# A change to a kernel

A Trainium2 kernel in raw Bass. Each change is traced through the code before it is run; then its result is given, and at the end why.

## The kernel

This version passes the check below. Parts that the changes do not touch are left out, as marked.

~~~python
from contextlib import ExitStack
import concourse.bass as bass
from concourse import mybir
F32 = mybir.dt.float32
BF16 = mybir.dt.bfloat16
I32 = mybir.dt.int32
U32 = mybir.dt.uint32
U8 = mybir.dt.uint8
ALU = mybir.AluOpType
ACT = mybir.ActivationFunctionType
AX = mybir.AxisListType
P = 128
B, S, D = 64, 64, 128
T = B * S
NT = T // P
H16, DH = 16, 8
HALF = H16 // 2
# ... lines 18 to 32 left out
class Core:
    def __init__(self, nc, ctx):
        self.nc, self.ctx = nc, ctx
        sb = self.sb
# ... lines 37 to 39 left out
        self.rstd = sb("rstd", [P, NT])
        self.nmr = sb("nmr", [P, NT])
        self.ctxT = sb("ctxT", [P, T])
# ... lines 43 to 48 stand in the diff
            self.tables[layer, "out"] = nc.dram_tensor(f"{layer}_rows_out", (top * T, D), F32).ap()
    def sb(self, name, shape, dt=F32):
        return self.ctx.enter_context(self.nc.sbuf_tensor(name, shape, dt))
class Phase:
# ... lines 53 to 63 left out
    def sb(self, name, shape, dt=F32):
        return self.ctx.enter_context(self.nc.sbuf_tensor(f"{self.name}_{name}", shape, dt, side=self.side))
    def ps(self, name, shape, dt=F32):
        return self.psum.enter_context(self.nc.psum_tensor(f"{self.name}_{name}", shape, dt, side=self.side))
    def sem(self, name):
        self.sems.append(self.nc.alloc_semaphore(f"{self.name}_{name}"))
        return self.sems[-1]
class Part(Phase):
    def __init__(self, phase, name, side):
        self.nc, self.name, self.sems, self.side = phase.nc, name, phase.sems, side
        self.ctx = phase.ctx.enter_context(ExitStack())
        self.psum = self.ctx.enter_context(ExitStack())
    def release_psum(self):
        self.psum.close()
    def release(self):
        self.ctx.close()
class Programs:
    def __init__(self, sync, tensor, scalar, vector, gpsimd):
        self.sync, self.tensor, self.scalar, self.vector, self.gpsimd = sync, tensor, scalar, vector, gpsimd
def reused(eng, sem, value):
    if not isinstance(value, int) or value > 0:
        eng.wait_ge(sem, value)
def flat(ap):
    return ap.rearrange("b s d -> (b s) d")
def setup(nc, core, x_dram, ctx_dram, g_xattn, g_ffn):
    G = 4
    with Phase(nc, "setup") as ph:
# ... lines 91 to 93 left out
        x_in, g_in, ctx_in = ph.sem("x_in"), ph.sem("g_in"), [ph.sem("ctx_in0"), ph.sem("ctx_in1")]
        filled, ident_done = ph.sem("filled"), ph.sem("ident_done")
        turned_ready, ctxT_done = ph.sem("turned_ready"), ph.sem("ctxT_done")
        summed, gates_done = ph.sem("summed"), ph.sem("gates_done")
# ... lines 98 to 111 left out
        def _(pool):
            pool.memset(core.ident[:, :], 0.0).then_inc(filled, 1)
            pool.memset(core.ones[:, :], 1.0).then_inc(filled, 1)
            pool.wait_ge(filled, 2)
# ... lines 116 to 128 left out
        def _(act):
            act.wait_ge(g_in, 32)
            nc.scalar.activation(core.gates[:, :], g_raw[:, :], ACT.Tanh).then_inc(gates_done, 1)
# ... lines 132 to 140 left out
def statistics(nc, ph, core, name=""):
# ... lines 142 to 146 left out
    stepped, nmr_ready = ph.sem(f"{name}stepped"), ph.sem(f"{name}nmr_ready")
    def on_vector(dve):
        V = nc.vector
        at, done = slice(0, NT), 0
        even, odd = core.bn[:, at, 1], core.bn[:, at, 4]
        V.tensor_tensor(gap[:, at], even, odd, ALU.subtract).then_inc(stepped, 1)
# ... lines 153 to 155 left out
        V.scalar_tensor_tensor(out=gap[:, at], in0=gap[:, at], scalar=0.25, in1=gap[:, at], op0=ALU.mult, op1=ALU.mult).then_inc(stepped, 1)
# ... lines 157 to 171 left out
        V.scalar_tensor_tensor(out=core.nmr[:, at], in0=core.mean[:, at], scalar=-1.0, in1=core.rstd[:, at], op0=ALU.mult, op1=ALU.mult
                               ).then_inc(nmr_ready, 1)
        dve.wait_ge(nmr_ready, 1)
    return on_vector, nmr_ready
def attention16_programs(nc, core, ph, gate, w_dram, b_dram, neg_steps, side=None, fills=(), routing=None, added=None):
# ... lines 177 to 183 left out
    shift = ph.sb("shift", [P, D])
# ... lines 185 to 200 left out
    neg = ph.sb("neg", [P, NT, S])
# ... lines 202 to 206 left out
    ps_o, ps_oT, ps_y = ps_b[:, 0:18 * HALF], ps_b[:, 2 * P:3 * P], ps_b[:, 3 * P:4 * P]
# ... lines 208 to 216 left out
    s = {n: ph.sem(n) for n in names}
# ... lines 218 to 223 left out
    if routing is not None:
        r, wg_dram, cap, route_gate = routing
        router = Router(nc, ph, core, r, wg_dram, cap, cap=cap)
        own_filled = ph.sem("own_filled")
# ... lines 228 to 230 left out
    for table in fills:
# ... lines 232 to 238 left out
    def sync(sp, between=None):
        for k in range(4):
            sp.dma_start(w[:, k, :], w_dram[k]).then_inc(s["w_in"], 16)
        for k in range(3):
            sp.dma_start(bias[:, k:k + 1], b_dram[k].rearrange("(r a) -> r a", a=1)).then_inc(s["b_in"], 16)
        sp.dma_start(bo[:, :], b_dram[3].rearrange("(a r) -> a r", a=1).broadcast_to([P, D])).then_inc(s["b_in"], 16)
        neg_dma(sp)
        if routing is not None:
            router.load(sp)
        if side is not None:
            side_tiles = side.rearrange("(n b) q (g h) k -> n (b q) g (h k)", b=2, g=G)
        for t in range(NT):
            if t == SIDE and between is not None:
                between(sp)
            if side is not None:
                reused(sp, s["masked"], t - SIDE + 1)
                sp.dma_start(side_buf[:, t % SIDE, :, :], side_tiles[t, :, :, :]).then_inc(s[f"side_in{t % SIDE}"], 16)
            if 2 <= t < 2 + len(fill_parts):
                part, width = fill_parts[t - 2]
                sp.wait_ge(s["fill_ready"], 2)
                sp.wait_ge(s["masked"], t - 1)
                if routing is not None and t - 2 < own_parts:
                    sp.dma_start(part, fill_rows[:, :, 0:width]).then_inc(own_filled, 16)
                else:
                    sp.dma_start(part, fill_rows[:, :, 0:width]).then_inc(s["tables_filled"], 16)
        sp.wait_ge(s["tables_filled"], 16 * (len(fill_parts) - (own_parts if routing is not None else 0)))
    def gpsimd(pool):
        pool.memset(which[:, :], 1.0).then_inc(s["filled"], 1)
        pool.memset(vbd[:, :, :, :, :, :], 0.0).then_inc(s["filled"], 1)
# ... lines 268 to 298 left out
            pool.tensor_tensor(core.x[:, t, :], core.x[:, t, :], shift[:, :], ALU.add).then_inc(s["x_shifted"], 1)
# ... lines 300 to 329 left out
            nc.tensor.transpose(ps_x, xn[:, t % 2, :], core.ident[:, :]).then_inc(s["xnT_ps"], 1)
# ... lines 331 to 470 left out
    def vector(dve):
        V = nc.vector
# ... lines 473 to 477 left out
        dve.wait_ge(s["w_in"], 64)
# ... lines 479 to 482 left out
        V.tensor_tensor(shift[:, :], ps_y, bo[:, :], ALU.add).then_inc(s["shift_ready"], 1)
        dve.wait_ge(s["which_ready"], 2)
        V.tensor_reduce(own[:, :], which[:, :].rearrange("p (g h) -> p h g", g=G), AX.X, ALU.add).then_inc(s["own_ready"], 1)
        dve.wait_ge(s["shift_ready"], 1)
        V.tensor_scalar(shift[:, :], shift[:, :], core.gates[:, gate:gate + 1], None, ALU.mult).then_inc(s["shift_gated"], 1)
# ... lines 488 to 498 left out
        def masked(t):
# ... lines 500 to 503 left out
            if side is None:
                V.tensor_tensor(s1[:, :, :].rearrange("p g (h k) -> p g h k", k=S), scored.rearrange("p g (h k) -> p g h k", k=S),
                                neg[:, t, :].unsqueeze(1).unsqueeze(1).broadcast_to([P, G, HG, S]), ALU.add).then_inc(s["masked"], 1)
# ... lines 507 to 524 left out
        def outputs(t):
# ... lines 526 to 532 left out
            V.tensor_tensor(o[:, :].rearrange("p (h d) -> p h d", d=DH), o_ps[:, :, 0:DH],
                            rden[:, :].unsqueeze(2).broadcast_to([P, H16, DH]), ALU.mult).then_inc(s["o_ready"], 1)
        def residual(t):
            if not is_tile(t):
                return
            dve.wait_ge(s["x_shifted"], t + 1)
# ... lines 539 to 572 left out
    def psum_free(pe):
        for name in ("masked", "q_ready", "k_ready", "xnT_ready", "o_ready", "oT_ready", "x_ready"):
            pe.wait_ge(s[name], NT)
        pe.wait_ge(s["v_ready"], 2 * NT)
        pe.wait_ge(s["pT_ready"], 2 * NT)
        if routing is not None:
            for name in ("turned_ready", "lg_read", "pos_read"):
                pe.wait_ge(router.s[name], NT // 4)
    return Programs(sync, tensor, scalar, vector, gpsimd), psum_free, router.scattered if routing is not None else None
class LastCombine:
    GROUP = 4
    NG = NT // GROUP
    def __init__(self, nc, core, ph, r, out, earlier):
        self.nc, self.core, self.r, self.out = nc, core, r, out
# ... lines 587 to 591 left out
        self.x_ready, self.stored = ph.sem("x_ready"), ph.sem("stored")
    def sync(self, sp):
        tiles = self.r.rows_out.rearrange("(k n p) d -> k p n d", k=2, p=P)
        for g in range(self.NG):
            at = slice(g * self.GROUP, (g + 1) * self.GROUP)
            for k in (1, 0):
                sp.dma_start(self.got[:, k, at, :], tiles[k, :, at, :]).then_inc(self.rows_arrived[g], 16)
        x_tiles = flat(self.out).rearrange("(n p) d -> p n d", p=P)
        for g in range(self.NG):
            at = slice(g * self.GROUP, (g + 1) * self.GROUP)
            sp.wait_ge(self.x_ready, (g + 1) * self.GROUP)
            sp.dma_start(x_tiles[:, at, :], self.core.x[:, at, :]).then_inc(self.stored, 16)
        sp.wait_ge(self.stored, 16 * self.NG)
# ... lines 605 to 614 left out
    def vector(self, dve):
        for t in range(NT):
            if t % self.GROUP == 0:
                dve.wait_ge(self.rows_arrived[t // self.GROUP], self.rows_base + 32)
            dve.wait_ge(self.added, self.added_base + t + 1)
            self.nc.vector.scalar_tensor_tensor(out=self.core.x[:, t, :], in0=self.got[:, 0, t, :], scalar=self.r.weight[:, 0, t:t + 1],
                                                in1=self.core.x[:, t, :], op0=ALU.mult, op1=ALU.add).then_inc(self.x_ready, 1)
def build(nc, a, out, stop):
    with ExitStack() as ctx:
        core = Core(nc, ctx)
        setup(nc, core, a["x"], a["ctx_1024"], a["g_xattn"], a["g_ffn"])
        def neg_of_mask(ph, neg, ready):
            raw = ph.sb("mask_raw", [P, NT, S], I32)
            mask_in = ph.sem("mask_in")
# ... lines 629 to 631 left out
            def vector(dve):
                dve.wait_ge(mask_in, 16)
                nc.vector.tensor_scalar(neg[:, :, :], raw[:, :, :], 0.0, MASKED, ALU.is_equal, ALU.mult).then_inc(ready, 1)
                dve.wait_ge(ready, 1)
# ... lines 636 to 639 left out
def neg_of_side(nc, a):
    def steps(ph, neg, ready):
        pad = ph.sb("pad", [P, NT, S], U8)
        side = ph.sb("side_mask", [P, S])
        neg_in = ph.sem("neg_in")
        halved = ph.sem("halved")
# ... lines 646 to 651 left out
        def vector(dve):
            dve.wait_ge(neg_in, 64)
            nc.vector.tensor_scalar(side[:, :], side[:, :], 0.5, None, ALU.mult).then_inc(halved, 1)
            dve.wait_ge(halved, 1)
            nc.vector.scalar_tensor_tensor(out=neg[:, :, :], in0=pad[:, :, :], scalar=MASKED / 2,
                                           in1=side[:, :].unsqueeze(1).broadcast_to([P, NT, S]),
                                           op0=ALU.mult, op1=ALU.add).then_inc(ready, 1)
            dve.wait_ge(ready, 1)
        return dma, vector
    return steps
def attentions_and_experts(nc, core, a, neg_of_mask):
    with Phase(nc, "l0f") as phase:
        r = Routing(phase, core, "l0", 1, 16)
        own = Part(phase, "l0a", "left")
        first, first_psum_free, rows_sent = attention16_programs(
            nc, core, own, 0, [a[f"L0_xattn_W{c}"] for c in "qkvo"], [a[f"L0_xattn_b{c}"] for c in "qkvo"], neg_of_mask,
            fills=[core.tables[k] for k in (("l0", "in"), ("l0", "out"), ("l3", "in"), ("l3", "out"))],
            routing=(r, a["L0_ffn_Wg"], T // 16, 4))
# ... lines 670 to 675 stand in the diff
        second, _, _ = attention16_programs(
            nc, core, Part(phase, "l1a", "left"), 1, [a[f"L1_xattn_W{c}"] for c in "qkvo"], [a[f"L1_xattn_b{c}"] for c in "qkvo"],
            neg_of_side(nc, a), side=a["fside_Bx16xSxS2_0"], added=added)
# ... lines 679 to 684 stand in the diff
                all_stored(sp)
                added.load_rows(sp)
            second.sync(sp, between=load_rows)
        @block.tensor
# ... lines 689 to 696 stand in the diff
            first.scalar(act)
            expert.scalar(act)
            second.scalar(act)
# ... lines 700 to 705 stand in the diff
        def _(pool):
            first.gpsimd(pool)
            expert.gpsimd(pool)
            second.gpsimd(pool)
class Routing:
    def __init__(self, ph, core, layer, top, experts):
        self.top, self.experts = top, experts
        self.rows_in, self.rows_out = core.tables[layer, "in"], core.tables[layer, "out"]
# ... lines 714 to 717 left out
class Router:
    QUAD = 4
    def __init__(self, nc, ph, core, r, wg_dram, stride, bg_dram=None, cap=None, clamp=None):
        self.nc, self.core, self.r = nc, core, r
        self.wg_dram, self.bg_dram, self.stride, self.cap, self.clamp = wg_dram, bg_dram, stride, cap, clamp
        E, top, Q = r.experts, r.top, self.QUAD
        sb = lambda name, shape, dt=F32: ph.sb(f"rt_{name}", shape, dt)
# ... lines 725 to 729 left out
        self.before, self.ones = sb("before", [P, P]), sb("ones", [P, P])
# ... lines 731 to 755 left out
        self.s = {n: ph.sem(f"rt_{n}") for n in names}
# ... lines 757 to 770 left out
    def prepare(self, pool):
        s, E, top = self.s, self.r.experts, self.r.top
        pool.memset(self.ones[:, :], 1.0).then_inc(s["consts"], 1)
# ... lines 774 to 778 left out
        if self.allots:
            pool.iota(self.starts_i[:, :], [[SLOTS, MORE_CHUNKS]], base=0, channel_multiplier=0).then_inc(s["filled"], 1)
# ... lines 781 to 789 left out
        if self.allots:
            pool.wait_ge(s["filled"], 1)
            pool.tensor_copy(self.starts[:, :], self.starts_i[:, :]).then_inc(s["filled"], 1)
# ... lines 793 to 797 left out
    def statistics(self, dve, q, summed):
        if not self.is_quad(q):
            return
        V, core, at = self.nc.vector, self.core, self.tiles(q)
# ... lines 802 to 804 left out
        V.tensor_tensor(gap, even, odd, ALU.subtract).then_inc(self.s["step"], 1)
# ... lines 806 to 808 left out
        V.scalar_tensor_tensor(out=gap, in0=gap, scalar=0.25, in1=gap, op0=ALU.mult, op1=ALU.mult).then_inc(self.s["step"], 1)
# ... lines 810 to 818 left out
        V.scalar_tensor_tensor(out=self.nmr[:, at], in0=mean, scalar=-0.5, in1=self.rstd[:, at], op0=ALU.mult, op1=ALU.mult
                               ).then_inc(self.s["stats_ready"], 1)
# ... lines 821 to 846 left out
        s, core, at = self.s, self.core, self.tiles(q)
# ... lines 848 to 902 left out
    def logits(self, pe, q, ps):
        if not self.is_quad(q):
            return
        E = self.r.experts
# ... lines 907 to 916 left out
        V, E, at, s = self.nc.vector, self.r.experts, self.tiles(q), self.s
# ... lines 918 to 933 left out
        V, E, at, s = self.nc.vector, self.r.experts, self.tiles(q), self.s
# ... lines 935 to 985 left out
    def spots(self, dve, q, ps):
        if not self.is_quad(q) or self.cap is None:
            return
        V, E, Q, s = self.nc.vector, self.r.experts, self.QUAD, self.s
        dve.wait_ge(s["pos_ps"], q + 1)
        pos = ps[:, 0:Q * E].rearrange("p (t e) -> p t e", e=E)
        self._step(dve, V.tensor_tensor(self.over[:, :, :], pos, self.over_tokens(self.full[:, :]), ALU.is_ge))
        V.scalar_tensor_tensor(out=self.spot[:, :, :], in0=self.over[:, :, :], scalar=NOWHERE, in1=pos, op0=ALU.mult, op1=ALU.add
                               ).then_inc(s["pos_read"], 1)
# ... lines 995 to 997 left out
        V, E, Q, at, s, top = self.nc.vector, self.r.experts, self.QUAD, self.tiles(q), self.s, self.r.top
# ... lines 999 to 1032 left out
        V, E, NC, s, r = self.nc.vector, self.r.experts, MORE_CHUNKS, self.s, self.r
# ... lines 1034 to 1072 left out
        V = self.nc.vector
# ... lines 1074 to 1080 left out
        V, w = self.nc.vector, self.r.weight
# ... lines 1082 to 1088 left out
def expert_programs(nc, core, ph, r, sets, inner, w1_dram, w2_dram, act_func, w3_dram=None, b1_dram=None, b2_dram=None, dynamic=False, earlier=None, rows_by_scalar=None):
    F = w1_dram.shape[2]
    FC = F // P
    A = CHUNK // P
# ... lines 1093 to 1108 left out
    ps_y = [ph.ps(f"ps_y{k}", [P, 512]) for k in range(A)]
# ... lines 1110 to 1145 left out
    def sync(sp, rows_ready=None, behind_first=None):
        def load_set(u, k):
            if not isinstance(u, int) or u > 0:
                passed(sp, "y_ready", u * STEP + (k + 1 - BUFS) * inner)
            e = u * BUFS + k
            if dynamic:
                at = r.chunk_expert[0:1, e:e + 1] if isinstance(e, int) else r.chunk_expert[0:1, bass.ts(e, 1)]
                e = sp.value_load(at, min_val=0, max_val=r.experts - 1)
            sp.dma_start(w1[:, k, :], w1_dram[e, :, :]).then_inc(sems[f"w_in{k}"], 16)
            if w3 is not None:
                sp.dma_start(w3[:, k, :], w3_dram[e, :, :]).then_inc(sems[f"w_in{k}"], 16)
            if b1 is not None:
                sp.dma_start(b1[:, k, :], b1_dram[e, :, :]).then_inc(sems[f"w_in{k}"], 16)
            if b2 is not None:
                sp.dma_start(b2[:, k, :], b2_dram[e, :, :].broadcast_to([P, D])).then_inc(sems[f"w_in{k}"], 16)
            sp.dma_start(w2[:, k, :, :], w2_tiles[e, :, :, :]).then_inc(sems[f"w_in{k}"], 16)
        def one(u, c):
            ahead = rows_ready is not None and isinstance(u, int) and u == 0
            if ahead and c == 0:
                for k in range(BUFS):
                    load_set(u, k)
                if rows_by_scalar is None:
                    rows_ready(sp)
            if not ahead and c % inner == 0:
                load_set(u, c // inner)
            if rows_by_scalar is None:
                load_rows(sp, u, c)
            if ahead and c == STEP - 1 and behind_first is not None:
                behind_first(sp)
        run(sp, one)
# ... lines 1176 to 1190 left out
                                     ).then_inc(sems["h_ps"], 1)
# ... lines 1192 to 1195 left out
                                     ).then_inc(sems["h_ps"], 1)
# ... lines 1197 to 1231 left out
    def vector(dve):
        def copy_x(u, c):
            q = u * STEP + c
            passed(dve, "xT_ps", q + 1)
            freed(dve, "h_ps", (q - 1) * FC)
            nc.vector.tensor_copy(xT[:, c % 2, :], ps_x[:, :]).then_inc(sems["xT_ready"], 1)
        def one(u, c):
            q, k, b = u * STEP + c, c // inner, c % 2
            if w3 is not None:
                for f in range(FC):
                    passed(dve, "s_ready", q * FC + (f + 1))
                    if f == 0:
                        freed(dve, "y_ps", q - 1)
                    nc.vector.tensor_tensor(hT[:, b, f, :], sT[:, f % 2, :], ps_h[2 + f % 2][:, 0:CHUNK], ALU.mult
                                            ).then_inc(sems["h_ready"], 1)
            if not is_last(u, c):
                copy_x(*((u, c + 1) if c + 1 < STEP else (u + 1, 0)))
            if b2 is not None:
                set_arrived(dve, u, c)
            passed(dve, "y_ps", q + 1)
            freed(dve, f"stored{b}", u * (8 * A * STEP) + 16 * A * (c // 2))
            nc.vector.tensor_copy(target[:, b, :], rows[:, c % ROWS, :, D]).then_inc(sems["target_ready"], 1)
            for a in range(A):
                if b2 is not None:
                    last = nc.vector.tensor_tensor(y[:, b, a, :], ps_y[a][:, 0:D], b2[:, k, :], ALU.add)
                else:
                    last = nc.vector.tensor_copy(y[:, b, a, :], ps_y[a][:, 0:D])
            last.then_inc(sems["y_ready"], 1)
        copy_x(0, 0)
        run(dve, one)
# ... lines 1262 to 1276 left out
    def psum_free(pe):
        passed(pe, "xT_ready", sets * inner)
        passed(pe, "h_ready", sets * inner * FC)
        passed(pe, "y_ready", sets * inner)
# ... lines 1281 to 1291 left out
def slotted_programs(nc, core, ph, held, r, stride, w1_dram, w2_dram, act_func, w3_dram=None, b1_dram=None, b2_dram=None, earlier=None):
    F = w1_dram.shape[2]
    FC = F // P
    E = r.experts
# ... lines 1296 to 1311 left out
    ps_y = [ph.ps(f"ps_y{k}", [P, 512]) for k in range(2)]
# ... lines 1313 to 1334 left out
            sp.dma_start(w2[:, e * F:e * F + F], w2_dram[e, :, :]).then_inc(sems["w_in"], 16)
        if b1 is not None:
            sp.dma_start(b1[:, :].rearrange("p (e f) -> p e f", e=E), b1_dram.rearrange("e p f -> p e f")).then_inc(sems["w_in"], 16)
        if b2 is not None:
            sp.dma_start(b2[:, :], b2_dram.rearrange("e a d -> a (e d)").broadcast_to([P, E * D])).then_inc(sems["w_in"], 16)
    def sync(sp, rows_ready, allotted):
        def load_first(q, e):
            k = q % ROWS
            freed(sp, "h_ps", (q - ROWS + 1) * FC)
            sp.dma_start(w1[:, k, :], w1_dram[e, :, :]).then_inc(sems[f"in{k}"], 16)
            if w3 is not None:
                sp.dma_start(w3[:, k, :], w3_dram[e, :, :]).then_inc(sems[f"in{k}"], 16)
        for q in range(ROWS):
            load_first(q, q)
        rows_ready(sp)
        for q in range(N):
            if q == E:
                sp.wait_ge(allotted, 1)
            if q < E:
                first, e = q * stride, q
                tile = r.rows_in[first:first + SLOTS, :]
            else:
                first = sp.value_load(r.chunk_base[0:1, q - E:q - E + 1], min_val=0, max_val=E * stride - SLOTS)
                e = first // stride
                tile = r.rows_in[bass.ds(first, SLOTS), :]
            if q >= ROWS:
                load_first(q, e)
            freed(sp, "y_ready", 2 * (q - ROWS + 1))
            sp.dma_start(rows[:, q % ROWS, :], tile).then_inc(sems[f"in{q % ROWS}"], 16)
# ... lines 1364 to 1379 left out
            last.then_inc(sems["h_ps"], 1)
# ... lines 1381 to 1391 left out
        before = None
# ... lines 1393 to 1415 left out
    def vector(dve, allotted, between=None):
        chosen = {}
        def gated(q, f):
# ... lines 1419 to 1436 left out
        def stored(q):
# ... lines 1438 to 1442 left out
            if b2 is not None:
                nc.vector.tensor_tensor(y[:, q % RING, :], ps_y[q % 2][:, 0:D], b2[:, columns(chosen.pop(q), D, 0, D)], ALU.add).then_inc(sems["y_ready"], 1)
            else:
                nc.vector.tensor_copy(y[:, q % RING, :], ps_y[q % 2][:, 0:D]).then_inc(sems["y_ready"], 1)
# ... lines 1447 to 1468 left out
    def psum_free(pe):
        passed(pe, "xT_ready", per_x * N)
        passed(pe, "h_ready", N * FC)
        passed(pe, "y_ready", 2 * N)
# ... lines 1473 to 1475 left out
    return Programs(sync, tensor, scalar, vector, gpsimd), load_weights, all_stored, psum_free, (sems, end)
class FirstCombine:
    GROUP = 8
    NG = NT // GROUP
    def __init__(self, nc, core, ph, r):
        self.nc, self.core, self.r = nc, core, r
        self.got = ph.sb("got", [P, NT, D])
        self.arrived = [ph.sem(f"rows_arrived{g}") for g in range(self.NG)]
        self.m, self.half = ph.sb("moments", [P, NT, 2]), ph.sb("half", [P, self.GROUP])
        self.veps, self.minus = ph.sb("veps", [P, NT]), ph.sb("minus", [P, NT])
        self.s = {n: ph.sem(n) for n in ("added", "summed", "aggregated", "filled", "root_steps", "nmr_ready")}
# ... lines 1487 to 1506 left out
    def ready(self, pool):
        pool.memset(self.half[:, :], -0.5).then_inc(self.s["filled"], 1)
        pool.wait_ge(self.s["filled"], 1)
# ... lines 1510 to 1520 left out
class Combine:
    def __init__(self, nc, core, ph, r, norm, gate):
        self.nc, self.core, self.r, self.norm, self.gate = nc, core, r, norm, gate
# ... lines 1524 to 1531 left out
        self.s = {n: ph.sem(n) for n in (
            "lnp_in filled gated shifted scaled summed bn_ready mom_ready root_steps normed gained added "
            "xbn_ready x_mom_ready eps_ready").split()}
        self.arrived = [ph.sem(f"arrived{q}") for q in range(self.NQ)]
# ... lines 1536 to 1550 left out
    def prepare(self, pool):
        pool.memset(self.half[:, :], -0.5).then_inc(self.s["filled"], 1)
        pool.memset(self.eps_squared[:, :], LN_EPS * LN_EPS).then_inc(self.s["filled"], 1)
        pool.memset(self.eps_once[:, :], LN_EPS).then_inc(self.s["filled"], 1)
    def gain(self, dve):
        V, s = self.nc.vector, self.s
        dve.wait_ge(s["lnp_in"], 32)
        for k in range(2):
            V.tensor_scalar(self.lnp[:, k, :], self.lnp[:, k, :], self.core.gates[:, self.gate:self.gate + 1], None, ALU.mult).then_inc(s["gated"], 1)
    def shift(self, dve, q):
# ... lines 1561 to 1563 left out
        dve.wait_ge(self.s["gated"], 2)
# ... lines 1565 to 1590 left out
    def root(self, pool, q):
# ... lines 1592 to 1595 left out
        pool.wait_ge(s["filled"], 3)
# ... lines 1597 to 1608 left out
    def update(self, pool, q):
# ... lines 1610 to 1612 left out
        pool.wait_ge(s["gated"], 2)
# ... lines 1614 to 1616 left out
        pool.tensor_tensor(got, got, self.lnp[:, 0, :].unsqueeze(1).broadcast_to([P, 4, D]), ALU.mult).then_inc(s["gained"], 1)
# ... lines 1618 to 1629 left out
    def x_eps_of(self, act, t):
        if not self.is_tile(t):
            return
        act.wait_ge(self.s["filled"], 3)
# ... lines 1634 to 1656 stand in the diff
        xnT = ph.sb("xnT", [P, 2, P])
        h = ph.sb("h", [P, 2, F])
        hT = ph.sb("hT", [P, 2, F])
        bn = ph.sb("bn", [P, 2, 6])
        mv = ph.sb("mv", [P, 2, 2])
        ve = ph.sb("ve", [P, 2, 1])
        rs = ph.sb("rs", [P, 2, 1])
        ps_x = [ph.ps(f"ps_x{k}", [P, P]) for k in range(2)]
# ... lines 1665 to 1671 stand in the diff
        def for_tile(part):
            def run(t, k):
                if not isinstance(t, int) or 0 <= t < NT:
                    part(t, k)
# ... lines 1676 to 1685 stand in the diff
                n = min(step, table.shape[0] - first)
                sp.dma_start(table[first:first + n, :].rearrange("(p a) d -> p a d", p=P), empty[:, 0:n // P, :]).then_inc(s["table_filled"], 16)
                count += 1
# ... lines 1689 to 1699 stand in the diff
                reused(pool, s["x_ready"], t - 1)
# ... lines 1701 to 1707 stand in the diff
                root(t + 2, t % 2)
# ... lines 1709 to 1727 stand in the diff
                reused(pe, s["xnT_ready"], t - 1)
                nc.tensor.transpose(ps_x[k][:, :], xn[:, k, :], core.ident[:, :]).then_inc(s["xnT_ps"], 1)
            @for_tile
            def hidden(t, k):
                pe.wait_ge(s["xnT_ready"], t + 1)
                reused(pe, s["h_ready"], t - 1)
                nc.tensor.matmul(ps_h[k][:, :], xnT[:, k, :], q_fc[:, :], start=True, stop=True).then_inc(s["h_ps"], 1)
# ... lines 1735 to 1742 left out
            def project(t, k):
                pe.wait_ge(s["hT_ready"], t + 1)
                reused(pe, s["x_ready"], t - 1)
                for f in range(FC):
                    last = nc.tensor.matmul(ps_y[k][:, :], hT[:, k, f * P:(f + 1) * P], w_out[:, f, :], start=(f == 0), stop=(f == FC - 1))
# ... lines 1748 to 1755 left out
        def _(act):
            @for_tile
            def turned_x(t, k):
                act.wait_ge(s["xnT_ps"], t + 1)
                reused(act, s["h_ps"], t - 1)
                nc.scalar.copy(xnT[:, k, :], ps_x[k][:, :]).then_inc(s["xnT_ready"], 1)
            @for_tile
            def hidden(t, k):
                act.wait_ge(s["h_ps"], t + 1)
# ... lines 1765 to 1776 left out
                turned_h(t, k)
                hidden(t + 2, k)
        @block.vector
# ... lines 1780 to 1812 stand in the diff
                V.tensor_scalar(xn[:, k, :], core.x[:, t, :], core.mean[:, bass.ts(t, 1)], core.rstd[:, bass.ts(t, 1)],
                                ALU.subtract, ALU.mult).then_inc(s["xn_ready"], 1)
            @for_tile
# ... lines 1816 to 1822 stand in the diff
                reused(dve, s["rs_ready"], t - 1)
                V.tensor_scalar(ve[:, k, :], mv[:, k, 1:2], LN_EPS, None, ALU.add).then_inc(s["ve_ready"], 1)
            @for_tile
            def residual(t, k):
                dve.wait_ge(s["y_ps"], t + 1)
                dve.wait_ge(s["rs_ready"], t + 1)
                dve.wait_ge(s["x_shifted"], t + 1)
# ... lines 1830 to 1836 stand in the diff
                residual(t - 1, (t - 1) % 2)
                variance(t + 2, t % 2)
def pair_programs(nc, core, ph, gate, wT_dram, b_dram, ctx_dram, pad_dram, r, gate_w, gate_b, temp):
# ... lines 1840 to 1845 left out
    neg = ph.sb("neg", [P, NT, P])
# ... lines 1847 to 1862 left out
    s = {n: ph.sem(n) for n in ("w_in pad_in across_ready neg_ready c_ps yp_ready first_ready xn_ready xnT_ps xnT_ready p_ps "
                                "xp_ready s_ps sum_max p_ready pT_ps pT_ready o_ps den_gate x_ready summed").split()}
    cx_in = [ph.sem(f"cx_in{k}") for k in range(CX)]
# ... lines 1866 to 1868 left out
    def sync(sp):
        sp.dma_start(wT[:, :], wT_dram).then_inc(s["w_in"], 16)
        sp.dma_start(b[:, :], b_dram.rearrange("(r a) -> r a", a=1)).then_inc(s["w_in"], 16)
        src = pad_dram.rearrange("(a b) k -> a (b k)", a=1)
        sp.dma_start(pad[:, :, :, :].rearrange("p b n k -> p (b n k)"), src.broadcast_to([P, NT * P])).then_inc(s["pad_in"], 16)
        ctx_tiles = flat(ctx_dram).rearrange("(n p) d -> p n d", p=P)
        for k in range(CX):
            part = slice(k * NT // CX, (k + 1) * NT // CX)
            sp.dma_start(cx[:, part, :], ctx_tiles[:, part, :]).then_inc(cx_in[k], 16)
        router.load(sp)
    def gpsimd(pool):
# ... lines 1880 to 1885 left out
        for t in range(G, NT):
            pool.tensor_scalar(xn[:, t, :], core.x[:, t, :], core.mean[:, t:t + 1], core.rstd[:, t:t + 1],
                               ALU.subtract, ALU.mult).then_inc(s["xn_ready"], 1)
# ... lines 1889 to 1892 left out
    def tensor(pe):
        pe.wait_ge(s["w_in"], 32)
# ... lines 1895 to 1899 left out
        def turn_x(c):
# ... lines 1901 to 1904 left out
            else:
                pe.wait_ge(s["xn_ready"], c * G)
# ... lines 1907 to 1909 left out
            last.then_inc(s["xnT_ps"], 1)
        def project(c):
            if not is_step(c):
                return
            pe.wait_ge(s["xnT_ready"], c + 1)
# ... lines 1915 to 1955 left out
    def scalar(act):
        nc.scalar.preload_act_table(ACT.Exp)
        act.wait_ge(s["w_in"], 32)
        def turned_x(c):
            if not is_step(c):
                return
            act.wait_ge(s["xnT_ps"], c + 1)
            reused(act, s["p_ps"], c)
            nc.scalar.copy(xnT[:, :], ps_x[:, :]).then_inc(s["xnT_ready"], 1)
# ... lines 1965 to 2000 left out
    def vector(dve):
        V = nc.vector
# ... lines 2003 to 2014 left out
        def softmax(c):
# ... lines 2016 to 2022 left out
            V.tensor_reduce(nmx[:, :], s1[:, :, :], AX.X, ALU.max, negate=True).then_inc(s["sum_max"], 1)
        def residual(c):
# ... lines 2025 to 2029 left out
            V.tensor_scalar(rgate[:, :], rg[:, :], core.gates[:, gate:gate + 1], None, ALU.mult).then_inc(s["den_gate"], 1)
# ... lines 2031 to 2055 left out
    def psum_free(pe):
        pe.wait_ge(s["yp_ready"], NSTEP)
        pe.wait_ge(s["xnT_ready"], NSTEP)
        pe.wait_ge(s["xp_ready"], NSTEP)
        pe.wait_ge(s["sum_max"], 2 * NSTEP)
        pe.wait_ge(s["pT_ready"], NSTEP)
        pe.wait_ge(s["x_ready"], NT)
        pe.wait_ge(router.s["turned_ready"], NT // 4)
        pe.wait_ge(router.s["allotted"], 1)
# ... lines 2065 to 2068 left out
def linear_programs(nc, core, ph, before, gate, wq_dram, wkv_dram, null_kv, lnq_g, lnq_b, lno_g, lno_b, wout_dram, r, wr_dram, stride, cap, route_gate):
    HD = 64
    H = 8
    I = H * HD
    J = I // P
# ... lines 2074 to 2088 left out
    w_out = ph.sb("w_out", [P, J, D])
# ... lines 2090 to 2092 left out
    ones = ph.sb("ones", [P, P])
    shift = ph.sb("shift", [P, D])
# ... lines 2095 to 2127 left out
    ps_x, ps_y, ps_m = ps_q[:, 0:P], ps_ym[:, 0:D], ps_ym[:, D:2 * D]
# ... lines 2129 to 2211 left out
            pool.tensor_tensor(core.x[:, t, :], core.x[:, t, :], shift[:, :], ALU.add).then_inc(s["x_shifted"], 1)
# ... lines 2213 to 2257 left out
            nc.tensor.transpose(ps_x, core.x[:, t, :], core.ident[:, :]).then_inc(s["xnT_ps"], 1)
# ... lines 2259 to 2470 left out
    def vector(dve):
        V = nc.vector
# ... lines 2473 to 2488 left out
        V.scalar_tensor_tensor(out=wqg[:, :], in0=ps_q[:, :], scalar=-1.0 / D, in1=wqc[:, :], op0=ALU.mult, op1=ALU.add).then_inc(s["weights_made"], 1)
# ... lines 2490 to 2494 left out
        V.scalar_tensor_tensor(out=w_out[:, :, :], in0=ps_kv[:, 0:D].unsqueeze(1).broadcast_to([P, J, D]), scalar=-1.0 / I, in1=w_log[:, :, :],
                               op0=ALU.mult, op1=ALU.add).then_inc(s["weights_made"], 1)
# ... lines 2497 to 2499 left out
        def key_maximum(t):
# ... lines 2501 to 2504 left out
            V.tensor_reduce(nmk0[:, t % 2, :], ps_kv[:, :].rearrange("p (c k) -> p c k", k=S), AX.X, ALU.max, negate=True).then_inc(s["mk_ready"], 1)
# ... lines 2506 to 2546 left out
        def query_maximum(t):
# ... lines 2548 to 2551 left out
            V.tensor_reduce(nmq[:, :], qb[:, t % 2, :, :], AX.X, ALU.max, negate=True).then_inc(s["mq_ready"], 1)
# ... lines 2553 to 2557 left out
        def outputs(t):
# ... lines 2559 to 2562 left out
            V.tensor_tensor(o1[:, t % 2, :].rearrange("p (j h d) -> p h j d", h=2, d=HD), o_view[:, :, :, 0:HD],
                            rq[:, :, :].unsqueeze(3).broadcast_to([P, 2, J, HD]), ALU.mult).then_inc(s["o1_ready"], 1)
# ... lines 2565 to 2574 left out
        def residual(t):
# ... lines 2576 to 2579 left out
            dve.wait_ge(s["x_shifted"], t + 1)
# ... lines 2581 to 2620 left out
    def psum_free(pe):
        for name in ("xnT_ready", "qsq_ready", "qb_ready", "kc_ready", "v_ready", "cmb_ready", "kS_ready", "qT_ready", "oT_ready", "o1_ready", "x_ready"):
            pe.wait_ge(s[name], NT)
        pe.wait_ge(router.s["turned_ready"], NT // 4)
        pe.wait_ge(router.s["lg_read"], NT // 4)
        pe.wait_ge(router.s["pos_read"], NT // 4)
        pe.wait_ge(router.s["allotted"], 1)
    return Programs(None, tensor, scalar, vector, gpsimd), weights, prepare, psum_free, router.scattered, router.s["allotted"]
def pairs_to_end(nc, core, a, r2, r3, out):
    with Phase(nc, "l23") as phase:
        small = Part(phase, "l2c", "left")
        combine = Combine(nc, core, small, r2, (a["L2_ffn_ln_g"], a["L2_ffn_ln_b"]), 6)
        before = Part(phase, "l2a", "left")
# ... lines 2634 to 2637 left out
        expert, expert_weights, all_stored, psum_free, used = slotted_programs(
# ... lines 2639 to 2658 left out
        last = LastCombine(nc, core, Part(phase, "l3c", "left"), r3, out, combine)
# ... lines 2660 to 2676 left out
        def _(pe):
# ... lines 2678 to 2680 left out
            psum_free(pe)
# ... lines 2682 to 2692 left out
        def _(dve):
            pairs.vector(dve)
            combine.gain(dve)
            def shift(q):
                combine.shift(dve, q - 16)
            expert.vector(dve, allotted, between=shift)
# ... lines 2699 to 2702 left out
        def _(pool):
# ... lines 2704 to 2706 left out
            prepare(pool)
            expert.gpsimd(pool)
            attention.gpsimd(pool)
# ... lines 2710 to 2716 stand in the diff
        r = Routing(ph, core, "l2", 2, 8)
        with Phase(nc, "l3f") as ph3:
            r3 = Routing(ph3, core, "l3", 2, 8)
            pairs_to_end(nc, core, a, r, r3, out)
LAYOUT = {
    "fside_Bx16xSxS2_0": lambda a: a.transpose(0, 2, 1, 3),
    "mask_BxS2_bf0": lambda a: a.reshape(-1, 2, a.shape[1]).transpose(1, 0, 2).reshape(2, -1),
# ... lines 2724 to 2727 left out
    "L1_ffn_W_fc": lambda a: a.T,
    "L1_ffn_W_proj": lambda a: a.T,
    "L1_ffn_ln_w": lambda a: a.reshape(-1, P).T,
    "L1_ffn_ln_b": lambda a: a.reshape(-1, P).T,
# ... lines 2732 to 2734 left out
    "L2_ffn_b1": lambda a: a.reshape(a.shape[0], -1, P).transpose(0, 2, 1),
    "L2_ffn_b2": lambda a: a.reshape(a.shape[0], 1, -1),
    "L2_ffn_w2": lambda a: a.reshape(a.shape[0], -1, P, a.shape[2]).transpose(0, 2, 1, 3).reshape(a.shape[0], P, -1),
    "L3_ffn_W2": lambda a: a.reshape(a.shape[0], -1, P, a.shape[2]).transpose(0, 2, 1, 3).reshape(a.shape[0], P, -1),
}
STOP = 99
def kernel(**inputs):
# ... lines 2742 to 2747 left out
    for name, a in inputs.items():
# ... lines 2749 to 2753 left out
        aps[name] = nc.dram_tensor(f"in_{name}", a.shape, _mybir.dt.from_np(a.dtype), kind="ExternalInput").ap()
# ... lines 2755 to 2758 left out
~~~

## The check

Each version is built for the chip and then run in the instruction-level simulator with its race detector on. The run must end, and the outputs must be finite and agree with the reference within bounds. A version can fail by a data race, a semaphore race, a deadlock, NaN or inf, wrong values, a read of memory that it has not written, or a refusal by the build. The simulator fills memory that was never written with NaN and refuses most reads of bytes that still belong to an earlier tile.

## Change 1, to the kernel above

~~~diff
--- before.py
+++ after.py
@@ -43,6 +43,7 @@
         self.ident = sb("ident", [P, P])
         self.ones = sb("ones", [1, P])
         self.gates = sb("gates", [P, 8])
+        self.q_fc, self.w_out, self.w_shift = sb("q_fc", [P, 4 * P]), sb("w_out", [P, 4, D]), sb("w_shift", [P, D])
         self.tables = {}
         for layer, slots, top in (("l0", T, 1), ("l2", 8 * L2_STRIDE + CHUNK, 2), ("l3", MAX_SLOTS + FILL * P, 2)):
             self.tables[layer, "in"] = nc.dram_tensor(f"{layer}_rows_in", (slots, ROW), F32).ap()
@@ -670,6 +671,9 @@
         own.release_psum()
         part = Part(phase, "l0e", "right")
         expert, all_stored, psum_free, _ = expert_programs(nc, core, part, r, 16, 1, a["L0_ffn_w1"], a["L0_ffn_w2"], ACT.Relu)
+        ternary_part = Part(phase, "l1w", "right")
+        ternary, ternary_psum_free = ternary_weights(nc, core, ternary_part, 5, a["L1_ffn_W_fc"], a["L1_ffn_W_proj"], a["L1_ffn_ln_w"], a["L1_ffn_ln_b"])
+        ternary_part.release_psum()
         part.release_psum()
         own.release()
         added = FirstCombine(nc, core, Part(phase, "l0c", "right"), r)
@@ -679,6 +683,7 @@
         block = phase.ctx.enter_context(nc.Block())
         @block.sync
         def _(sp):
+            ternary.sync(sp)
             first.sync(sp)
             expert.sync(sp, rows_ready=rows_sent)
             def load_rows(sp):
@@ -689,8 +694,10 @@
         def _(pe):
             first.tensor(pe)
             first_psum_free(pe)
+            ternary.tensor(pe)
             expert.tensor(pe)
             psum_free(pe)
+            ternary_psum_free(pe)
             second.tensor(pe)
         @block.scalar
         def _(act):
@@ -700,6 +707,7 @@
         @block.vector
         def _(dve):
             first.vector(dve)
+            ternary.vector(dve)
             expert.vector(dve)
             second.vector(dve)
         @block.gpsimd
@@ -1634,23 +1642,79 @@
         act.wait_ge(self.s["x_mom_ready"], t + 1)
         self.nc.scalar.activation(self.eps[:, t:t + 1], self.x_moments[:, t, 1:2], ACT.Identity, scale=LN_EPS, bias=self.eps_squared[:, :]
                                   ).then_inc(self.s["eps_ready"], 1)
-def ternary_ffn(nc, core, name, gate, wfcT_dram, wprojT_dram, ln_w, ln_b, table):
+def ternary_weights(nc, core, ph, gate, wfcT_dram, wprojT_dram, ln_w, ln_b):
     F = wfcT_dram.shape[1]
     FC = F // P
+    wfc = ph.sb("wfc", [P, F])
+    wproj = ph.sb("wproj", [P, FC, D])
+    pos = ph.sb("pos", [P, F])
+    neg = ph.sb("neg", [P, F])
+    q_proj = ph.sb("q_proj", [P, FC, D])
+    lnw = ph.sb("lnw", [P, FC])
+    lnb = ph.sb("lnb", [P, FC])
+    sums = ph.sb("sums", [P, 2])
+    thr = ph.sb("thr", [P, 4])
+    ones = ph.sb("ones", [P, P])
+    ps_w = ph.ps("ps_w", [P, 512])
+    q_fc, w_out, shift = core.q_fc, core.w_out, core.w_shift
+    s = {n: ph.sem(n) for n in "w_in filled summed0 sums_ps signs quantised shift_ps shift_ready gated col_ps folded".split()}
+    def sync(sp):
+        sp.dma_start(wfc[:, :], wfcT_dram).then_inc(s["w_in"], 16)
+        sp.dma_start(wproj[:, :, :], wprojT_dram.rearrange("(f p) d -> p f d", p=P)).then_inc(s["w_in"], 16)
+        sp.dma_start(lnw[:, :], ln_w).then_inc(s["w_in"], 16)
+        sp.dma_start(lnb[:, :], ln_b).then_inc(s["w_in"], 16)
+    def tensor(pe):
+        pe.wait_ge(s["filled"], 1)
+        pe.wait_ge(s["summed0"], 2)
+        nc.tensor.matmul(ps_w[:, 0:2], ones[:, :], sums[:, :], start=True, stop=True).then_inc(s["sums_ps"], 1)
+        pe.wait_ge(s["quantised"], 3)
+        for f in range(FC):
+            last = nc.tensor.matmul(ps_w[:, P:P + D], lnb[:, f:f + 1].broadcast_to([P, P]), q_proj[:, f, :], start=(f == 0), stop=(f == FC - 1))
+        last.then_inc(s["shift_ps"], 1)
+        pe.wait_ge(s["gated"], 1)
+        pe.wait_ge(s["shift_ready"], 1)
+        for f in range(FC):
+            last = nc.tensor.matmul(ps_w[:, 2 * P:2 * P + D], ones[:, :], w_out[:, f, :], start=(f == 0), stop=(f == FC - 1))
+        last.then_inc(s["col_ps"], 1)
+    def vector(dve):
+        V = nc.vector
+        V.memset(ones[:, :], 1.0).then_inc(s["filled"], 1)
+        dve.wait_ge(s["w_in"], 64)
+        for k, w in enumerate((wfc[:, :], wproj[:, :, :].rearrange("p f d -> p (f d)"))):
+            V.tensor_reduce(sums[:, k:k + 1], w, AX.X, ALU.add, apply_absolute_value=True).then_inc(s["summed0"], 1)
+        dve.wait_ge(s["sums_ps"], 1)
+        V.tensor_scalar(thr[:, 0:2], ps_w[:, 0:2], 1.0 / (P * F), 1e-6, ALU.mult, ALU.add).then_inc(s["signs"], 1)
+        dve.wait_ge(s["signs"], 1)
+        V.tensor_scalar(thr[:, 2:4], thr[:, 0:2], -0.5, None, ALU.mult).then_inc(s["signs"], 1)
+        dve.wait_ge(s["signs"], 2)
+        V.tensor_scalar(thr[:, 0:2], thr[:, 0:2], 0.5, None, ALU.mult).then_inc(s["signs"], 1)
+        dve.wait_ge(s["signs"], 3)
+        for k, (w, q) in enumerate(((wfc[:, :], q_fc[:, :]), (wproj[:, :, :].rearrange("p f d -> p (f d)"), q_proj[:, :, :].rearrange("p f d -> p (f d)")))):
+            n = 3 + 2 * k
+            reused(dve, s["quantised"], k)
+            V.tensor_scalar(pos[:, :], w, thr[:, k:k + 1], None, ALU.is_gt).then_inc(s["signs"], 1)
+            V.tensor_scalar(neg[:, :], w, thr[:, 2 + k:3 + k], None, ALU.is_lt).then_inc(s["signs"], 1)
+            dve.wait_ge(s["signs"], n + 2)
+            V.tensor_tensor(q, pos[:, :], neg[:, :], ALU.subtract).then_inc(s["quantised"], 1)
+        dve.wait_ge(s["quantised"], 2)
+        V.tensor_tensor(w_out[:, :, :], q_proj[:, :, :], lnw[:, :].unsqueeze(2).broadcast_to([P, FC, D]), ALU.mult).then_inc(s["quantised"], 1)
+        dve.wait_ge(s["quantised"], 3)
+        V.tensor_scalar(w_out[:, :, :], w_out[:, :, :], core.gates[:, gate:gate + 1], None, ALU.mult).then_inc(s["gated"], 1)
+        dve.wait_ge(s["shift_ps"], 1)
+        V.tensor_scalar(shift[:, :], ps_w[:, P:P + D], core.gates[:, gate:gate + 1], None, ALU.mult).then_inc(s["shift_ready"], 1)
+        dve.wait_ge(s["col_ps"], 1)
+        dve.wait_ge(s["gated"], 1)
+        V.scalar_tensor_tensor(out=w_out[:, :, :], in0=ps_w[:, 2 * P:2 * P + D].unsqueeze(1).broadcast_to([P, FC, D]), scalar=-1.0 / F, in1=w_out[:, :, :],
+                               op0=ALU.mult, op1=ALU.add).then_inc(s["folded"], 1)
+    def psum_free(pe):
+        pe.wait_ge(s["folded"], 1)
+        pe.wait_ge(s["shift_ready"], 1)
+    return Programs(sync, tensor, None, vector, None), psum_free
+def ternary_ffn(nc, core, name, table):
+    F = core.q_fc.shape[1]
+    FC = F // P
     with Phase(nc, name) as ph:
-        wfc = ph.sb("wfc", [P, F])
-        wproj = ph.sb("wproj", [P, FC, D])
-        pos = ph.sb("pos", [P, F])
-        neg = ph.sb("neg", [P, F])
-        q_fc = ph.sb("q_fc", [P, F])
-        q_proj = ph.sb("q_proj", [P, FC, D])
-        w_out = ph.sb("w_out", [P, FC, D])
-        lnw = ph.sb("lnw", [P, FC])
-        lnb = ph.sb("lnb", [P, FC])
-        shift = ph.sb("shift", [P, D])
-        sums = ph.sb("sums", [P, 2])
-        thr = ph.sb("thr", [P, 4])
-        ones = ph.sb("ones", [P, P])
+        q_fc, w_out, shift = core.q_fc, core.w_out, core.w_shift
         half = ph.sb("half", [P, 1])
         empty = ph.sb("empty", [P, FILL, ROW])
         xn = ph.sb("xn", [P, 2, D])
@@ -1665,7 +1729,7 @@
         ps_h = [ph.ps(f"ps_h{k}", [P, F]) for k in range(2)]
         ps_t = [ph.ps(f"ps_t{k}", [P, F]) for k in range(2)]
         ps_y = [ph.ps(f"ps_y{k}", [P, D]) for k in range(2)]
-        s = {n: ph.sem(n) for n in ("w_in filled summed0 sums_ps signs quantised shift_ps shift_ready gated col_ps folded x_shifted xn_ready xnT_ps xnT_ready h_ps "
+        s = {n: ph.sem(n) for n in ("filled x_shifted xn_ready xnT_ps xnT_ready h_ps "
                                     "h_ready bn_ready mv_ready ve_ready rs_ready hT_ps hT_ready y_ps x_ready summed empty_ready table_filled").split()}
         root_on_vector, nmr_ready = statistics(nc, ph, core)
         block = ph.ctx.enter_context(nc.Block())
@@ -1676,10 +1740,6 @@
             return run
         @block.sync
         def _(sp):
-            sp.dma_start(wfc[:, :], wfcT_dram).then_inc(s["w_in"], 16)
-            sp.dma_start(wproj[:, :, :], wprojT_dram.rearrange("(f p) d -> p f d", p=P)).then_inc(s["w_in"], 16)
-            sp.dma_start(lnw[:, :], ln_w).then_inc(s["w_in"], 16)
-            sp.dma_start(lnb[:, :], ln_b).then_inc(s["w_in"], 16)
             sp.wait_ge(s["empty_ready"], 2)
             count, step = 0, P * FILL
             for first in range(0, table.shape[0], step):
@@ -1689,11 +1749,10 @@
             sp.wait_ge(s["table_filled"], 16 * count)
         @block.gpsimd
         def _(pool):
-            pool.memset(ones[:, :], 1.0).then_inc(s["filled"], 1)
             pool.memset(half[:, :], -0.5).then_inc(s["filled"], 1)
             pool.memset(empty[:, :, 0:D], 0.0).then_inc(s["empty_ready"], 1)
             pool.memset(empty[:, :, D:ROW], NOWHERE).then_inc(s["empty_ready"], 1)
-            pool.wait_ge(s["filled"], 2)
+            pool.wait_ge(s["filled"], 1)
             @for_tile
             def root(t, k):
                 pool.wait_ge(s["ve_ready"], t + 1)
@@ -1701,7 +1760,6 @@
                 pool.tensor_tensor(rs[:, k, :], ve[:, k, :], half[:, :], ALU.pow).then_inc(s["rs_ready"], 1)
             @for_tile
             def shifted(t, k):
-                pool.wait_ge(s["shift_ready"], 1)
                 pool.wait_ge(s["xn_ready"], t + 1)
                 pool.tensor_tensor(core.x[:, t, :], core.x[:, t, :], shift[:, :], ALU.add).then_inc(s["x_shifted"], 1)
             for t in range(-3, NT + 1):
@@ -1709,19 +1767,6 @@
                 shifted(t + 2, t % 2)
         @block.tensor
         def _(pe):
-            pe.wait_ge(s["filled"], 2)
-            pe.wait_ge(s["summed0"], 2)
-            nc.tensor.matmul(ps_y[0][:, 0:2], ones[:, :], sums[:, :], start=True, stop=True).then_inc(s["sums_ps"], 1)
-            pe.wait_ge(s["quantised"], 3)
-            for f in range(FC):
-                last = nc.tensor.matmul(ps_y[0][:, 0:D], lnb[:, f:f + 1].broadcast_to([P, P]), q_proj[:, f, :], start=(f == 0), stop=(f == FC - 1))
-            last.then_inc(s["shift_ps"], 1)
-            pe.wait_ge(s["gated"], 1)
-            for f in range(FC):
-                last = nc.tensor.matmul(ps_y[1][:, 0:D], ones[:, :], w_out[:, f, :], start=(f == 0), stop=(f == FC - 1))
-            last.then_inc(s["col_ps"], 1)
-            pe.wait_ge(s["shift_ready"], 1)
-            pe.wait_ge(s["folded"], 1)
             @for_tile
             def turn_x(t, k):
                 pe.wait_ge(s["xn_ready"], t + 1)
@@ -1780,33 +1825,6 @@
         def _(dve):
             V = nc.vector
             root_on_vector(dve)
-            dve.wait_ge(s["w_in"], 64)
-            for k, w in enumerate((wfc[:, :], wproj[:, :, :].rearrange("p f d -> p (f d)"))):
-                V.tensor_reduce(sums[:, k:k + 1], w, AX.X, ALU.add, apply_absolute_value=True).then_inc(s["summed0"], 1)
-            dve.wait_ge(s["sums_ps"], 1)
-            V.tensor_scalar(thr[:, 0:2], ps_y[0][:, 0:2], 1.0 / (P * F), 1e-6, ALU.mult, ALU.add).then_inc(s["signs"], 1)
-            dve.wait_ge(s["signs"], 1)
-            V.tensor_scalar(thr[:, 2:4], thr[:, 0:2], -0.5, None, ALU.mult).then_inc(s["signs"], 1)
-            dve.wait_ge(s["signs"], 2)
-            V.tensor_scalar(thr[:, 0:2], thr[:, 0:2], 0.5, None, ALU.mult).then_inc(s["signs"], 1)
-            dve.wait_ge(s["signs"], 3)
-            for k, (w, q) in enumerate(((wfc[:, :], q_fc[:, :]), (wproj[:, :, :].rearrange("p f d -> p (f d)"), q_proj[:, :, :].rearrange("p f d -> p (f d)")))):
-                n = 3 + 2 * k
-                reused(dve, s["quantised"], k)
-                V.tensor_scalar(pos[:, :], w, thr[:, k:k + 1], None, ALU.is_gt).then_inc(s["signs"], 1)
-                V.tensor_scalar(neg[:, :], w, thr[:, 2 + k:3 + k], None, ALU.is_lt).then_inc(s["signs"], 1)
-                dve.wait_ge(s["signs"], n + 2)
-                V.tensor_tensor(q, pos[:, :], neg[:, :], ALU.subtract).then_inc(s["quantised"], 1)
-            dve.wait_ge(s["quantised"], 2)
-            V.tensor_tensor(w_out[:, :, :], q_proj[:, :, :], lnw[:, :].unsqueeze(2).broadcast_to([P, FC, D]), ALU.mult).then_inc(s["quantised"], 1)
-            dve.wait_ge(s["quantised"], 3)
-            V.tensor_scalar(w_out[:, :, :], w_out[:, :, :], core.gates[:, gate:gate + 1], None, ALU.mult).then_inc(s["gated"], 1)
-            dve.wait_ge(s["shift_ps"], 1)
-            V.tensor_scalar(shift[:, :], ps_y[0][:, 0:D], core.gates[:, gate:gate + 1], None, ALU.mult).then_inc(s["shift_ready"], 1)
-            dve.wait_ge(s["col_ps"], 1)
-            dve.wait_ge(s["gated"], 1)
-            V.scalar_tensor_tensor(out=w_out[:, :, :], in0=ps_y[1][:, 0:D].unsqueeze(1).broadcast_to([P, FC, D]), scalar=-1.0 / F, in1=w_out[:, :, :],
-                                   op0=ALU.mult, op1=ALU.add).then_inc(s["folded"], 1)
             @for_tile
             def normalise(t, k):
                 reused(dve, s["xnT_ps"], t - 1)
@@ -1816,7 +1834,6 @@
             def variance(t, k):
                 dve.wait_ge(s["h_ready"], t + 1)
                 V.bn_stats(bn[:, k, :], h[:, k, :]).then_inc(s["bn_ready"], 1)
-                dve.wait_ge(s["w_in"], 64)
                 dve.wait_ge(s["bn_ready"], t + 1)
                 V.bn_aggr(mv[:, k, :], bn[:, k, :]).then_inc(s["mv_ready"], 1)
                 dve.wait_ge(s["mv_ready"], t + 1)
@@ -1830,7 +1847,6 @@
                 V.scalar_tensor_tensor(out=core.x[:, t, :], in0=ps_y[k][:, :], scalar=rs[:, k, :],
                                        in1=core.x[:, t, :], op0=ALU.mult, op1=ALU.add).then_inc(s["x_ready"], 1)
                 dve.wait_ge(s["x_ready"], t + 1)
-                dve.wait_ge(s["w_in"], 64)
                 V.bn_stats(core.bn[:, t, :], core.x[:, t, :]).then_inc(s["summed"], 1)
             for t in range(-3, NT + 1):
                 normalise(t + 3, (t + 1) % 2)
@@ -2710,7 +2726,7 @@
             third.gpsimd(pool)
             last.gpsimd(pool)
 def build_rest(nc, core, a, out, stop):
-    ternary_ffn(nc, core, "l1f", 5, a["L1_ffn_W_fc"], a["L1_ffn_W_proj"], a["L1_ffn_ln_w"], a["L1_ffn_ln_b"], core.tables["l2", "in"])
+    ternary_ffn(nc, core, "l1f", core.tables["l2", "in"])
     if stop <= 4:
         return
     with Phase(nc, "l2f") as ph:
~~~

### Trace

1. Hunks, in order.
- Core gains q_fc [128,512], w_out [128,4,128], w_shift [128,128], all fp32.
- The l0f phase gains `ternary_part` on the right side, allocated after the expert; its PSUM is released before the expert's.
- Sync, tensor and vector each gain ternary programs; the tensor queue also gains `ternary_psum_free`.
- `ternary_weights` is new: scratch tiles, one bank `ps_w`, 12 semaphores.
- `ternary_ffn` loses the weight tiles, 11 semaphores, the DMAs, the `ones` memset, the weight matmuls, the weight vector work and the waits on `w_in`, `shift_ready`, `folded`; `filled` drops from 2 to 1.
- `build_rest` passes fewer arguments.

2. Shapes. Does `4 * P` equal F? The ffn allocates `ps_h` and `ps_t` as `[P, F]`, two each, beside two ps_x and two ps_y: eight banks only if F is at most 512. `q_fc[:, :]` is written from `pos` of [P,F], so F must be 512. L1's weight shape is not printed; a four-times hidden width on D = 128 gives 512. Then FC = 4 matches `[P, 4, D]`. `F = core.q_fc.shape[1]` gives the same 512.

3. Space. Core grows by 2048 + 2048 + 512 = 4608 bytes per partition in every phase. The l1w part adds wfc, wproj, pos, neg, q_proj (5 x 2048), ones 512, and lnw, lnb, sums, thr (16 + 16 + 8 + 16): 10808 bytes in l0f. The totals of l0f and l23 cannot be formed, since most allocations are left out. This stays open as a risk.

4. PSUM allocation. Own's banks are released before the expert allocates. The routing uses T // 16 = 256 slots per expert with inner = 1, so CHUNK is 256 if one chunk covers an expert, and A = 2. The expert then holds two ps_y, ps_x and two to four ps_h: at most seven. `ps_w` [128,512] is one more, at most eight. Release order is ternary first, then expert: last in, first out on the right side.

5. Bank handover into `ps_w`. Could a reader of the first attention still use that bank? The tensor queue runs `first.tensor`, `first_psum_free`, then `ternary.tensor`. The free routine waits masked, q, k, xnT, o, oT and x at 32, v and pT at 64, and three router semaphores at 8. Vector reads such as the initial shift sit earlier on the vector queue than the waited increments, and `first.vector` waits `shift_ready` itself. That closes it on the printed names.

6. Handover out. `second` may take the `ps_w` bank from the left. The tensor queue runs `ternary_psum_free` first: folded ≥ 1 and shift_ready ≥ 1. The third reader, the threshold op, is finished earlier by `dve.wait_ge(s["signs"], 1)`, which precedes folded. No tensor write of `second` can meet a ternary read. The expert's own banks are disjoint, since both were live at allocation.

7. Inside `ps_w`: three matmul groups share one bank where formerly there were two.
- Group 1 writes columns 0:2; vector reads them after sums_ps 1. Group 2 waits quantised 3, which follows signs 1, so that read is over.
- Group 2 writes 128:256. Vector reads it after shift_ps 1 and raises shift_ready.
- Group 3 writes 256:384, after gated 1 and the newly placed `pe.wait_ge(s["shift_ready"], 1)`. Without it the write could collide with the shift read; the line is present.
- The folded read follows col_ps 1.
As the Trainium skill's PSUM page states, `first_mm` clears bits over the bank but not data. No two groups are open at once, so every sum is intact.

8. Semaphore values. signs: 1, 2, 3; k=0 raises it twice and waits n+2 = 5; k=1 waits quantised 1, raises to 7, waits 7. quantised: 1, 2, then 3. w_in: four DMAs, waited at the full 64, so partial arrivals cannot satisfy it. summed0 waited at 2, filled at 1. `ones` is now set by a vector memset of a [128,128] SBUF tile, legal there, and the tensor engine waits filled before reading it. Every final value has a waiter, so the phase-end clear leaves no late increment.

9. In-place updates of w_out. First write waits quantised 2; the gating waits quantised 3; PE reads after gated 1; the fold waits col_ps 1 and gated 1, so PE has finished reading. Its only PSUM tensor operand is in0; in1 is SBUF. lnb is read by PE after quantised 3, which follows the vector wait of 64.

10. Does the inserted work form a cycle? PE needs vector to reach `ternary.vector`, after `first.vector`. That needs only the first attention and its router, whose PE work lies in `first.tensor`. Ternary vector needs PE at `ternary.tensor`, after `first_psum_free`, whose counts come from work ahead of `ternary.vector`. The DMAs head the sync queue and wait for nothing. Neither engine needs `expert` first, so no cycle appears. Expert programs merely start later on both queues.

11. Reuse of scratch. The l1w SBUF is not released inside l0f, so FirstCombine's tiles lie beyond it; `second` takes own's left region. The early DMAs write right-side bytes perhaps used by setup; `first.sync` likewise begins with unconditional loads, and both come after the setup phase. The phase and block exit code is left out.

12. Removed waits in the ffn.
- filled: only the `half` memset increments it now, so `wait_ge(filled, 1)` covers the root. PE's `filled` wait protected `ones`, which is gone.
- shift_ready on pool and PE: shift is complete before `ternary_psum_free` passes in l0f.
- folded on PE: also waited by PE in l0f, so w_out is complete before `second.tensor`.
- w_in in `variance` and `residual`: `bn_ready` t+1 and `x_ready` t+1 still guard the actual read-after-write pairs.
- q_fc: vector waits quantised 2 before w_out, and folded comes later.
Cross-phase visibility to pool and PE rests on the block end, as core.x crossing does; its code is not printed.

13. Loop trips in the ffn. At t=-3, `normalise(0)` writes xn after `root_on_vector` waits nmr_ready 1, so mean and rstd are settled. `turn_x(0)` waits xn_ready 1, `hidden(0)` waits xnT_ready 1, `project(0)` waits hT_ready 1 and writes ps_y[0], which no setup read uses any longer. A middle trip, shifted(16), waits xn_ready 17 before altering core.x. The last, residual(31), waits y_ps, rs_ready and x_shifted at 32. Pool adds shift only after normalise has read that tile.

14. Weighing. No printed line gives a race, cycle or wrong count. What remains is unseen space: 4608 bytes everywhere and 15416 bytes in l0f, plus one net semaphore rise of 12 in that phase. The riskiest new access is group 3's write into the bank still holding the shift sum, closed by `pe.wait_ge(s["shift_ready"], 1)`. The forecast is a pass, with a build refusal for space as the main alternative.

Verdict before the run: it passes the check (chance of passing: 84 in 100).

### Result

The version passed the check. It also gave the right result on a Trainium2 chip.

## Why change 1 passed

A near version failed with a data race:

~~~text
PsumBankConflict: PSUM bank conflict (core 0): DVE READ(l1w_ps_w) and the earlier PE WRITE(l1w_ps_w) both use PSUM bank 0, partitions 0-31, and nothing orders them: the earlier instruction is PE instruction #1434 and engine DVE is only synchronized with PE instructions through #1430.
Prior Instruction I-2783 :  PE Matmult out=[dt.float32@l1w_ps_w_set+256:[[512, 128], [1, 128]]] in=[dt.float32@w_out_set+384:[[512, 128], [1, 128]], dt.float32@l1w_ones_set:[[128, 128], [1, 128]]] start_tensor_calc=False stop_tensor_calc=True tile_size=(128, 128) tile_position=(0, 0)  update:S[l1w_col_ps]++1
[cut]
~~~

From that version to this one:

~~~diff
--- before.py
+++ after.py
@@ -1673,4 +1673,5 @@
         last.then_inc(s["shift_ps"], 1)
         pe.wait_ge(s["gated"], 1)
+        pe.wait_ge(s["shift_ready"], 1)
         for f in range(FC):
             last = nc.tensor.matmul(ps_w[:, 2 * P:2 * P + D], ones[:, :], w_out[:, f, :], start=(f == 0), stop=(f == FC - 1))
~~~

The easiest place to break is the single bank `ps_w`, which now holds three matmul groups. The removed code put the shift sum in `ps_y[0]` and the column sum in `ps_y[1]`, so the column matmuls could not meet the shift read in one bank. Here the shift sum is in columns 128:256 and the column sum in 256:384 of the same bank.

Vector raises `gated` before it reads the shift sum, so `pe.wait_ge(s["gated"], 1)` does not order that read. `pe.wait_ge(s["shift_ready"], 1)` does, because `shift_ready` is raised by the reading instruction.

The near version lacks only that line. Its message names a DVE read and PE #1434, whose output is `l1w_ps_w_set+256`, whose input is `w_out_set+384`, and which raises `l1w_col_ps`: the f = 3 matmul of the column group. Vector was synchronized only through #1430, likely the last shift matmul, with four column matmuls after it. The reader is likely the `V.tensor_scalar` that writes `shift`.

The deciding rule is the message's: the two accesses share bank 0 and partitions 0-31 with nothing ordering them. The Trainium skill's PSUM page agrees: disjoint columns of one bank and quadrant still collide on the chip, with an error and wrong reads. The near version on a chip: not run.

The trace in hindsight. The forecast was right, and step 7 decided it, naming both the hazard and its closing line.

False counts:
- Step 1, "12 semaphores": `ternary_weights` makes 11.
- Step 1, "loses the weight tiles, 11 semaphores": the ffn loses 10, since `filled` stays.
- Step 14, "one net semaphore rise of 12": 11.
- Step 14, "4608 bytes everywhere": in the ffn phase 15416 bytes of tiles go, a net fall of 10808.

Step 2 inferred F. Steps 3, 4, 5, 10, 11 and 12 leaned partly on left-out lines: space, bank counts, the first attention's reads and block exit. The pass settles that the build fits, that the simulated run ends, and that its race detector found nothing in the bank handovers; the chip run gave the right result.

To carry over. When matmul groups that had separate PSUM banks are packed into one and share a quadrant, check that every vector read of an earlier group is ordered against each later group's matmuls (awaited by the tensor engine before the first of them, or itself waiting for the last), even where the columns are disjoint.
